# A change to a kernel

A Trainium2 kernel in raw Bass. Each change is traced through the code before it is run; then its result is given, and at the end why.

## The inputs

The reference program's inputs, by name, type and shape:

~~~text
x: float32 [16, 64, 128]
ctx_1024: float32 [16, 64, 128]
mask_BxS2_bk0: bool [16, 64]
L0_attn_x_proj_mu: float32 [128]
L0_attn_xl_w1: float32 [32, 128]
L0_attn_xl_w2: float32 [160, 32]
L0_attn_xl_b2: float32 [160]
L0_attn_x_out_w: float32 [128, 160]
L0_attn_x_bias: float32 [5, 128]
L0_attn_r_w: float32 [64, 128]
L0_attn_w_w1: float32 [64, 128]
L0_attn_w_w2: float32 [64, 64]
L0_attn_w_b: float32 [64]
L0_attn_k_w: float32 [64, 128]
L0_attn_v_w: float32 [128, 128]
L0_attn_g_w: float32 [128, 128]
L0_attn_bonus: float32 [4, 16]
L0_attn_gn_weight: float32 [128]
L0_attn_gn_bias: float32 [128]
L0_attn_o_w: float32 [128, 128]
L0_xattn_W_Q: float32 [128, 128]
L0_xattn_b_Q: float32 [128]
L0_xattn_W_K: float32 [128, 128]
L0_xattn_b_K: float32 [128]
L0_xattn_W_V: float32 [128, 128]
L0_xattn_b_V: float32 [128]
L0_xattn_W_O: float32 [128, 128]
L0_xattn_b_O: float32 [128]
L0_ffn_router_w1: float32 [128, 128]
L0_ffn_router_w2: float32 [128, 16]
L0_ffn_w1: float32 [16, 128, 256]
L0_ffn_w2: float32 [16, 128, 256]
L0_ffn_w3: float32 [16, 256, 128]
~~~

## The kernel

This version passes the check below. Parts that the changes do not touch are left out, as marked.

~~~python
from contextlib import ExitStack
import concourse.bass as bass
from concourse import mybir
F32 = mybir.dt.float32
BF16 = mybir.dt.bfloat16
U8 = mybir.dt.uint8
U32 = mybir.dt.uint32
F32R = mybir.dt.float32r
ALU = mybir.AluOpType
ACT = mybir.ActivationFunctionType
AX_X = mybir.AxisListType.X
P = 128
B, S, D = 16, 64, 128
NPAIR = B // 2
HP = NPAIR // 2
HT = HP * P
NH, DK, DV = 4, 16, 32
XH, XD = 16, 8
R = 32
E, DFF, CAP = 16, 256, 32
EG = 4
EPS = 1e-5
MASKED = -1e30
KRING = 2
WARM0 = 9
WRING = 4
ROWS = [0, 1]
GATHER = [(0, 0), (1, 0), (0, 1), (1, 1)]
GBANK = [2, 3, 4, 5]
GACT = [4] * (NPAIR // 2) + [3] * (NPAIR // 2)
AFTER = [dict(oT=6, proj=7, x2T=6, hr=7, lg=6), dict(oT=4, proj=5, x2T=4, hr=5, lg=7)]
TAIL = [dict(o=0, oT=2, proj=3, x1T=2, q=0), dict(o=7, oT=6, proj=7, x1T=6, q=7)]
TURN = [5] * 13 + [0, 1, 2]
LEVELS = [1, 2, 4, 8, 16, 32]
def decoder_kernel(nc, ap, cols, out):
    with ExitStack() as ctx:
        def sb(name, shape, dt=F32):
            return ctx.enter_context(nc.sbuf_tensor(name, shape, dt))
        def sem(name):
            return ctx.enter_context(nc.semaphore(name))
        def sbuf(stack):
            return lambda name, shape, dt=F32: stack.enter_context(nc.sbuf_tensor(name, shape, dt))
# ... lines 43 to 47 left out
        res = sb("res", [P, 2, HP, D])
        stats = sb("stats", [P, 2, HP, 6])
        mv = sb("mv", [P, 2, HP, 2])
        veps = sb("veps", [P, 2, HP])
        std = sb("std", [P, 2, HP])
        rstd = sb("rstd", [P, 2, HP])
        x1 = sb("x1", [P, 2, HP, D])
        x2 = sb("x2", [P, 2, HP, D])
        x3 = x1
# ... lines 57 to 132 left out
        def const(name):
            pack, rows, at, n = cols[name]
            return {"w0": w0, "wa": wa, "wb": wb, "cb": cb}[pack][0:rows, at:at + n]
        ident = const("ident")
        ps = ctx.enter_context(nc.psum_tensor("ps", [P, 8, 512], F32))
        def bank(hf, i):
            return ps[:, 4 * hf + i, :]
        ld_x, ld_w0, ld_wa, ld_xtm, ld_ctx, ld_wb = [sem(f"ld_x{hf}") for hf in range(2)], sem("ld_w0"), sem("ld_wa"), sem("ld_xtm"), sem("ld_ctx"), sem("ld_wb")
        ld_c, ld_e = sem("ld_c"), [sem(f"ld_e{q}") for q in range(2)]
        stored = sem("stored")
# ... lines 143 to 156 left out
        def _(sp):
            for hf in range(2):
                sp.dma_start(xT[:, 8 * hf:8 * hf + 8].rearrange("p b s -> p (b s)"), ap["xT"][:, HT * hf:HT * hf + HT]).then_inc(ld_x[hf], 16)
            sp.dma_start(ctxT[:].rearrange("p a b s -> p (a b s)"), ap["ctxT"]).then_inc(ld_ctx, 16)
            sp.dma_start(wb[:], ap["wb"]).then_inc(ld_wb, 16)
            sp.dma_start(cb[:], ap["cb"]).then_inc(ld_c, 16)
            sp.dma_start(key_mask[:], ap["key_mask"]).then_inc(ld_c, 16)
            sp.dma_start(x_tm[:], ap["x"].rearrange("(n a) s d -> (a s) n d", a=2)).then_inc(ld_xtm, 16)
            for k in range(E // 2):
                if 2 * k >= WRING:
                    sp.wait_ge(s["wl_done"], 2 * k - WRING + 2)
                at = 2 * k % WRING
                sp.dma_start(ew[:, at:at + 2].rearrange("p e w f -> p (e w f)"), ap["ew"][:, 2 * k * 3 * DFF:(2 * k + 2) * 3 * DFF]).then_inc(ld_e[k % 2], 16)
            for hf in range(2):
                sp.wait_ge(s["x3_done"], hf + 1)
                sp.dma_start(out[8 * hf:8 * hf + 8].rearrange("(n a) s d -> (a s) n d", a=2), x3[:, hf]).then_inc(stored, 16)
            sp.wait_ge(stored, 32)
        def token_delta(engine, hf):
            engine.wait_ge(ld_x[hf], 16)
            bs = slice(8 * hf, 8 * hf + 8)
            engine.tensor_tensor(delta[:, bs, 1:S], xT[:, bs, 0:S - 1], xT[:, bs, 1:S], ALU.subtract).then_inc(delta_done[hf], 1)
            engine.tensor_scalar(delta[:, bs, 0:1], xT[:, bs, 0:1], -1.0, None, ALU.mult).then_inc(delta_done[hf], 1)
        @block.tensor
        def _(pe):
            def stay_warm(n, b):
                for _ in range(n):
                    pe.matmul(ps[:, b, :], zeros[:, 0:P], zeros[:], start=True, stop=True)
# ... lines 184 to 205 left out
            def split(n, hf, w, b, at):
                src = shiftd[:, hf, n, :].rearrange("p (n a s) -> p a n s", a=2, s=S)
                for par in range(2):
                    mm = pe.matmul(bank(hf, b)[64 * par:64 * par + 64, at:at + HP * S], w, src[:, par],
                                   start=True, stop=True)
                return mm
# ... lines 212 to 237 left out
            def gates(hf):
                pe.wait_ge(shifted[hf], 5)
                for n in range(HP):
                    mm = pe.matmul(bank(hf, 0)[:, n * D:(n + 1) * D], shiftd[:, hf, 4, n * P:(n + 1) * P], const("g_wT"),
                                   start=True, stop=True)
                mm.then_inc(s["g_mm"], 1)
            def context_keys(hf):
                if hf == 0:
                    pe.wait_ge(ld_ctx, 16)
                    pe.wait_ge(ld_wb, 16)
                pe.wait_ge(s["expw_done"], hf + 1)
                for g in range(2):
                    for par in range(2):
                        mm = pe.matmul(bank(hf, 1)[64 * par:64 * par + 64, g * 256:(g + 1) * 256], const("W_K")[:, 64 * g:64 * g + 64],
                                       ctxT[:, HP * hf:HP * hf + HP, par, :], start=True, stop=True)
                mm.then_inc(s["kv_mm"], 1)
            def context_values(hf):
                pe.wait_ge(s["gate_done"], hf + 1)
                for b in range(8):
                    for hh in range(2):
                        mm = pe.matmul(bank(hf, 0)[64 * hh:64 * hh + 64, b * 64:b * 64 + 64], ctxT[:, HP * hf + b // 2, b % 2, :],
                                       const("W_V2")[:, hh * 64:hh * 64 + 64], start=True, stop=True)
                mm.then_inc(s["kv_mm"], 1)
# ... lines 261 to 292 left out
            for hf in range(2):
# ... lines 294 to 296 left out
                for q in range(HP):
                    if q % 2 == 1:
                        stay_warm(1, 1)
                    for h in range(NH):
                        for par in range(2):
                            rows = slice(64 * par, 64 * par + 64)
                            mm = pe.matmul(ps[:, TAIL[hf]["o"]][rows, q * D + h * DV:q * D + (h + 1) * DV], attT[rows, hf, q * NH + h, :],
                                           v_tm[rows, hf, q, h * DV:(h + 1) * DV], start=True, stop=True)
                mm.then_inc(s["o_mm"], 1)
            def transposes(b, src, signal):
                for q in range(HP):
                    mm = pe.transpose(ps[:, b, q * P:(q + 1) * P], src[:, q, :], ident)
                mm.then_inc(s[signal], 1)
            def project(hf, b, w):
                for q in range(HP):
                    mm = pe.matmul(ps[:, b, q * P:(q + 1) * P], oT[:, hf, q * P:(q + 1) * P], w, start=True, stop=True)
                mm.then_inc(s["proj_mm"], 1)
            for hf in range(2):
                stay_warm((24, 0)[hf], 1)
                pe.wait_ge(s["gout_done"], hf + 1)
                transposes(TAIL[hf]["oT"], gout[:, hf], "oT_mm")
                stay_warm(3, 1)
                pe.wait_ge(s["oT_done"], hf + 1)
                project(hf, TAIL[hf]["proj"], const("o_wT"))
            for hf in range(2):
                stay_warm((12, 0)[hf], 1)
                pe.wait_ge(s["x1_done"], hf + 1)
                transposes(TAIL[hf]["x1T"], x1[:, hf], "x1T_mm")
            for hf in range(2):
                pe.wait_ge(s["x1T_done"], hf + 1)
                src = xTn[:, hf, :].rearrange("p (n a s) -> p a n s", a=2, s=S)
                for g in range(2):
                    for par in range(2):
                        mm = pe.matmul(ps[64 * par:64 * par + 64, TAIL[hf]["q"], g * 256:(g + 1) * 256], const("W_Q")[:, 64 * g:64 * g + 64],
                                       src[:, par], start=True, stop=True)
                mm.then_inc(s["q_mm"], 1)
            pe.wait_ge(s["vhead_done"], 2)
            N2 = 2 * NPAIR
            def scores(i):
                q, g = i // 2, i % 2
                if i % NPAIR == 0:
                    pe.wait_ge(s["qdiag_done"], i // NPAIR + 1)
                if g == 0:
                    pe.wait_ge(s["khead_done"], q + 1)
                if i >= 2:
                    pe.wait_ge(s["scen_done"], i - 1)
                pe.matmul(ps[:, i % 2, :], qdiag[:, g, q, :], khead[:, g, q % KRING], start=True, stop=False)
                pe.matmul(ps[:, i % 2, :], const("parsel"), mask_row[:, q, None, :].broadcast_to([2, 8, S]),
                          start=False, stop=True).then_inc(s["s_mm"], 1)
            def weigh(i):
                q, g = i // 2, i % 2
                if i >= 2:
                    pe.wait_ge(s["pT_done"], i - 1)
                pe.wait_ge(s["prob_done"], i + 1)
                for c in range(4):
                    mm = pe.transpose(ps[:, 2 + i % 2, c * P:(c + 1) * P], prob[:, i % 2, c * P:(c + 1) * P], ident)
                mm.then_inc(s["pT_mm"], 1)
            def values(i):
                q, g = i // 2, i % 2
                pe.wait_ge(s["pT_done"], i + 1)
                if q >= 2 and g == 0:
                    pe.wait_ge(s["oatt_done"], q - 1)
                o = ps[:, 4 + q % 2, 0:288].rearrange("p (a c x) -> p a c x", a=2, c=8)
                for c in range(4):
                    mm = pe.matmul(o[:, :, 4 * g + c, :], probT[:, i % 2, c, :],
                                   vhead[:, q, :, 4 * g + c].rearrange("p a h x -> p a (h x)"), start=True, stop=True)
                mm.then_inc(s["pv_mm"], 1)
            def turn_outputs(hf):
                pe.wait_ge(s["oatt_done"], HP * hf + HP)
                transposes(AFTER[hf]["oT"], oatt[:, HP * hf:HP * hf + HP].rearrange("p n h d -> p n (h d)"), "oT_mm")
            def project_outputs(hf):
                pe.wait_ge(s["oT_done"], 2 + hf + 1)
                project(hf, AFTER[hf]["proj"], const("W_O"))
            def turn_x2(hf):
                pe.wait_ge(s["x2_done"], hf + 1)
                transposes(AFTER[hf]["x2T"], x2[:, hf], "x2T_mm")
            def router_hidden(hf):
                pe.wait_ge(s["x2T_done"], hf + 1)
                pe.matmul(ps[:, AFTER[hf]["hr"], :], const("router_w1"), xTn[:, hf, :], start=True, stop=True).then_inc(s["hr_mm"], 1)
            def router_logits(hf):
                pe.wait_ge(s["hr_done"], hf + 1)
                for second in range(2):
                    for g in range(4):
                        b = 2 * g + second
                        mm = pe.matmul(ps[2 * E * g:2 * E * g + 2 * E, AFTER[hf]["lg"], 0:S], const("router_w2")[:, (1 - second) * E:(3 - second) * E],
                                       hr[:, hf, b * S:(b + 1) * S], start=(second == 0), stop=(second == 1), skip_group_check=True)
                mm.then_inc(s["lg_mm"], 1)
            for i in range(N2 + 2):
                if i < N2:
                    scores(i)
                if 1 <= i < N2 + 1:
                    if i >= 14:
                        stay_warm(3, 6)
                    weigh(i - 1)
                if i >= 2:
                    values(i - 2)
                if i == 11:
                    turn_outputs(0)
                if i == 12:
# ... lines 396 to 398 left out
                if i == 17:
                    router_hidden(0)
            turn_outputs(1)
            stay_warm(3, 2)
            project_outputs(1)
            router_logits(0)
            stay_warm(18, 2)
            turn_x2(1)
            stay_warm(3, 2)
            router_hidden(1)
            def columns(hf):
                pe.wait_ge(s["lexp_done"], hf + 1)
                pe.wait_ge(s["dwgt_done"], hf + 1)
                b = AFTER[hf]["lg"]
                for eg in range(4):
                    pe.matmul(ps[:, b, 128 + eg * 8:136 + eg * 8], didx[:, hf, EG * eg:EG * eg + EG, :].rearrange("p e j -> p (e j)"),
                              const("bsel8b"), start=True, stop=True)
                    mm = pe.matmul(ps[:, b, 192 + eg * 8:200 + eg * 8], dwgt[:, hf, EG * eg:EG * eg + EG, :].rearrange("p e j -> p (e j)"),
                                   const("bsel8"), start=True, stop=True)
                mm.then_inc(s["col_mm"], 1)
            def row(q):
                if q % HP == 0:
                    pe.wait_ge(s["didx_done"], q // HP + 1)
                if q >= 2:
                    pe.wait_ge(s["pick_done"], q - 1)
                pe.matmul(ps[:, ROWS[q % 2], :], const("bsel")[:, (q % HP) * P:(q % HP + 1) * P],
                          didx[:, q // HP].rearrange("p e j -> p (e j)"), start=True, stop=True).then_inc(s["row_mm"], 1)
            def gather(q):
# ... lines 427 to 430 left out
                for k, (par, part) in enumerate(GATHER):
                    rows = slice(64 * par, 64 * par + 64)
                    if q >= 1:
                        if k < GACT[q - 1]:
                            pe.wait_ge(s["xg_act"], sum(GACT[:q - 1]) + k + 1)
                        else:
                            pe.wait_ge(s["xg_dve"], q - NPAIR // 2)
                    if k == 0:
                        stay_warm(1, GBANK[0])
# ... lines 440 to 462 left out
            pe.wait_ge(s["xg_act"], sum(GACT))
            pe.wait_ge(s["xg_dve"], NPAIR // 2)
            stay_warm(2, 0)
            def three(out_ps, w_at, rhs_h, rhs_l, first, last):
                w_h, w_l = wh[:, w_at[0], w_at[1], w_at[2]], wl[:, w_at[0], w_at[1], w_at[2]]
                pe.matmul(out_ps, w_h, rhs_h, start=first, stop=False)
                pe.matmul(out_ps, w_h, rhs_l, start=False, stop=False)
                return pe.matmul(out_ps, w_l, rhs_h, start=False, stop=last)
            def up(e):
                pe.wait_ge(s["wl_done"], e + 1)
                for f in range(2):
                    fs = slice(f * P, (f + 1) * P)
                    r_h, r_l = (x[:, e].rearrange("p b j -> p (b j)") for x in (xh, xl))
                    if e >= 1:
                        pe.wait_ge(s["sg_done"], 2 * (e - 1) + f + 1)
                    three(ps[:, 2 * f, :], (e % 3, 0, fs), r_h, r_l, True, True).then_inc(s["gate_mm"], 1)
                    if e >= 1:
                        pe.wait_ge(s["hid_done"], 2 * (e - 1) + f + 1)
                    three(ps[:, 2 * f + 1, :], (e % 3, 1, fs), r_h, r_l, True, True).then_inc(s["up_mm"], 1)
            def down(e):
                if e >= 1:
                    pe.wait_ge(s["yT_done"], e)
                for f in range(2):
                    pe.wait_ge(s["hl_done"], 2 * e + f + 1)
                    mm = three(ps[:, 4, :], (e % 3, 2, slice(f * P, (f + 1) * P)), hid_h[:, e % 2, f, :], hid_l[:, e % 2, f, :], f == 0, f == 1)
                mm.then_inc(s["y_mm"], 1)
            def turn(k):
                eg, t = k // 4, k % 4
                pe.wait_ge(s["yT_done"], EG * eg + EG)
                if 1 <= k <= 12:
                    pe.wait_ge(s["y_done"], k)
                for b in range(4):
                    mm = pe.transpose(ps[:, TURN[k], b * P:(b + 1) * P],
                                      yT[:, eg % 2, 4 * t + b].rearrange("p e j -> p (e j)"), ident)
                mm.then_inc(s["yTT_mm"], 1)
            def put(k):
                eg, t = k // 4, k % 4
                if k < 12:
                    pe.wait_ge(s["y_done"], k + 1)
                elif k % 2 == 0:
                    pe.wait_ge(s["y_done"], 13 + (k - 12) // 2)
                else:
                    pe.wait_ge(s["y_act"], 1 + (k - 12) // 2)
                if k == 0:
                    pe.wait_ge(s["pcol_done"], 2)
                if k % 2 == 0:
                    pe.wait_ge(s["place_done"], k // 2 + 1)
                for b in range(4):
                    bb = 4 * t + b
                    q, par = bb // 2, bb % 2
                    mm = pe.matmul(ps[64 * par:64 * par + 64, 6 + q // HP, (q % HP) * D:(q % HP + 1) * D], place[:, eg, bb, :], y[:, k % 4, b, :],
                                   start=(eg == 0 and q % HP == 0), stop=(eg == 3), skip_group_check=True)
                mm.then_inc(s["moe_mm"], 1)
# ... lines 516 to 520 left out
                if e >= 5:
                    turn(e - 5)
                if e >= 1:
                    down(e - 1)
                if e == 1:
                    columns(1)
            for k in range(12, 16):
                turn(k)
            for k in range(11, 16):
                put(k)
        @block.gpsimd
        def _(pool):
            done = [0]
            def link(ins):
                done[0] += 1
                ins.then_inc(pool_chain, 1)
                pool.wait_ge(pool_chain, done[0])
            for t in (kbonus, kdecay):
                pool.memset(t[:], 0.0).then_inc(s["zeroed"], 1)
            pool.memset(minus_half[:], -0.5).then_inc(s["eps_done"], 1)
            pool.memset(eps[:], EPS).then_inc(s["eps_done"], 1)
            token_delta(pool, 1)
            xh = xT[:].rearrange("p (f b) s -> p f (b s)", f=2)
# ... lines 544 to 551 left out
            for lv in range(5):
                n = LEVELS[lv]
                for hf in range(2):
# ... lines 555 to 562 left out
                    tot = total[lv][:, hf].rearrange("p g (b two) -> p g b two", two=2)
                    pool.tensor_tensor(total[lv + 1][:, hf], tot[:, :, :, 0], tot[:, :, :, 1], ALU.mult).then_inc(s["upd_t"], 1)
                    pool.wait_ge(s["upd_t"], 2 * lv + hf + 1)
                    for par in range(2):
# ... lines 567 to 577 left out
            for hf in range(2):
                half_gate = gate_t[:, hf].rearrange("p (q d) -> p q d", d=D)
                pool.wait_ge(s["ghalf_done"], hf + 1)
                pool.tensor_tensor(gate[:, hf].rearrange("p (q d) -> p q d", d=D), half_gate,
                                   const("gnw")[:, None, :].broadcast_to([P, HP, D]), ALU.mult).then_inc(s["gw_done"], 1)
                pool.wait_ge(s["gw_done"], hf + 1)
                pool.tensor_tensor(half_gate, half_gate, const("gnb")[:, None, :].broadcast_to([P, HP, D]), ALU.mult).then_inc(s["gb_done"], 1)
            pool.wait_ge(s["eps_done"], 2)
            def inverse_deviation(k, hf):
                pool.wait_ge(s["veps_done"], 2 * (k - 1) + hf + 1)
                pool.tensor_tensor(rstd[:, hf], veps[:, hf], minus_half[:], ALU.pow).then_inc(s["rstd_done"], 1)
            for hf in range(2):
                pool.wait_ge(s["kc_done"], hf + 1)
                for q in range(HP):
                    if hf == 0 and q == KRING:
                        for h2 in range(2):
                            pool.wait_ge(s["x1T_mm"], h2 + 1)
                            pool.tensor_tensor(x1[:, h2], x1[:, h2], const("b_O")[:, None, :].broadcast_to([P, HP, D]), ALU.add).then_inc(s["x1b_done"], 1)
                    if HP * hf + q >= KRING:
                        pool.wait_ge(s["s_mm"], 2 * (HP * hf + q - KRING) + 2)
                    for g in range(2):
                        kq = kc[:, hf, g, q, None, :].broadcast_to([P, 8, S])
                        mm = pool.tensor_tensor(khead[:, g, q % KRING], kq, const("hm8")[:, :, None].broadcast_to([P, 8, S]), ALU.mult)
                    mm.then_inc(s["khead_done"], 1)
            for hf in range(2):
                inverse_deviation(1, hf)
                pool.wait_ge(s["x2h_done"], hf + 1)
                pool.tensor_tensor(x2l[:, hf], x2[:, hf], x2h[:, hf].bitcast(F32), ALU.subtract).then_inc(s["x2l_done"], 1)
            def rest_of_weights(e):
                pool.wait_ge(s["wh_done"], e + 1)
                pool.tensor_tensor(wl[:, e % 3], ew[:, e % WRING], wh[:, e % 3].bitcast(F32), ALU.subtract).then_inc(s["wl_done"], 1)
            for hf in range(2):
                pool.wait_ge(s["topw_done"], hf + 1)
                pool.tensor_tensor(dwgt[:, hf], topw[:, hf, None, :].broadcast_to([P, E, CAP]),
                                   const("hme")[:, :, None].broadcast_to([P, E, CAP]), ALU.mult).then_inc(s["dwgt_done"], 1)
            for e in range(E):
                rest_of_weights(e)
                if 5 <= e < 13:
                    eg, hf = (e - 5) // 2, (e - 5) % 2
                    pool.wait_ge(s["eq_done"], e - 4)
                    pl = place[:, eg, 8 * hf:8 * hf + 8, :]
                    pool.tensor_tensor(pl, pl, pcol[:, hf, 1, eg, :, None].broadcast_to([P, 8, S]), ALU.mult).then_inc(s["place_done"], 1)
            for hf in range(2):
                inverse_deviation(2, hf)
        @block.scalar
        def _(act):
            done = [0]
            def link(ins):
                done[0] += 1
                ins.then_inc(act_chain, 1)
                act.wait_ge(act_chain, done[0])
# ... lines 629 to 634 left out
            for hf in range(2):
                act.wait_ge(s["mix_mm"], 2 * hf + 1)
                act.activation(mixA[:, hf, :], bank(hf, 1), ACT.Tanh, bias=const("xl_b2")).then_inc(s["mixA_done"], 1)
                act.wait_ge(s["mix_mm"], 2 * hf + 2)
                act.activation(mixB[:, hf, :], bank(hf, 2), ACT.Tanh, bias=const("xl_b24")).then_inc(s["mixB_done"], 1)
            act.wait_ge(ld_wa, 16)
            for hf in range(2):
# ... lines 642 to 660 left out
            def decays(hf):
                act.wait_ge(s["w2_mm"], hf + 1)
                act.activation(expw[:, hf, :], bank(hf, 1)[:, 0:HP * S], ACT.Exp, bias=const("w_b")).then_inc(s["expw_done"], 1)
                act.wait_ge(s["expw_done"], hf + 1)
                for h in range(NH):
                    tt = total[0][:, hf].rearrange("p (q h) s -> p q h s", h=NH)[:, :, h, :]
                    mm = act.activation(tt, expw[:, hf, :].rearrange("p (q s) -> p q s", s=S), ACT.Exp, scale=-1.0)
                mm.then_inc(s["tot_ready"], 1)
# ... lines 669 to 698 left out
            for hf in range(2):
                act.wait_ge(s["gvar_done"], hf + 1)
                act.activation(gstd[:, hf], gvar[:, hf], ACT.Sqrt, bias=eps[:], scale=1.0 / DV).then_inc(s["gstd_done"], 1)
            def copy_T(dst, hf, b, mm_sem, k, done_sem):
                act.wait_ge(s[mm_sem], k)
                act.activation(dst[:, hf, :], ps[:, b, :], ACT.Copy).then_inc(s[done_sem], 1)
            for hf in range(2):
                copy_T(oT, hf, TAIL[hf]["oT"], "oT_mm", hf + 1, "oT_done")
            for hf in range(2):
                act.wait_ge(s["var_done"], hf + 1)
                act.activation(std[:, hf], mv[:, hf, :, 1], ACT.Sqrt, bias=eps[:]).then_inc(s["std_done"], 1)
            for hf in range(2):
                copy_T(xTn, hf, TAIL[hf]["x1T"], "x1T_mm", hf + 1, "x1T_done")
            act.wait_ge(s["const_done"], 1)
            act.wait_ge(s["zeroed"], 4)
            def queries(hf):
                act.wait_ge(s["q_mm"], hf + 1)
                for g in range(2):
                    for par in range(2):
                        rows = slice(64 * par, 64 * par + 64)
                        mm = act.activation(qdiag[rows, g, HP * hf:HP * hf + HP, 64 * par:64 * par + 64],
                                            ps[rows, TAIL[hf]["q"], 256 * g:256 * g + 256].rearrange("p (q s) -> p q s", s=S),
                                            ACT.Identity, bias=bqs[rows, g:g + 1], scale=XD ** -0.5)
                mm.then_inc(s["qdiag_done"], 1)
            queries(0)
            N2 = 2 * NPAIR
            for i in range(N2 + 1):
                if i == 12:
                    copy_T(oT, 0, AFTER[0]["oT"], "oT_mm", 3, "oT_done")
                if i < N2:
# ... lines 729 to 737 left out
                        act.wait_ge(s["pv_mm"], i - 2)
                    act.activation(probT[:, (i - 1) % 2].rearrange("p c q -> p (c q)"), ps[:, 2 + (i - 1) % 2, :], ACT.Copy).then_inc(s["pT_done"], 1)
            def router_tanh(hf):
                act.wait_ge(s["hr_mm"], hf + 1)
                act.activation(hr[:, hf, :], ps[:, AFTER[hf]["hr"], :], ACT.Tanh, scale=0.5).then_inc(s["th_done"], 1)
            def round_x2(hf):
                act.wait_ge(s["x2_done"], hf + 1)
                act.activation(x2h[:, hf], x2[:, hf], ACT.Copy).then_inc(s["x2h_done"], 1)
            def router_exp(hf):
                act.wait_ge(s["lmax_done"], hf + 1)
                act.activation(lexp[:, hf, :], ps[:, AFTER[hf]["lg"], 0:S], ACT.Exp, bias=lmax[:, hf:hf + 1], scale=0.5,
                               accum_out=lsum[:, hf:hf + 1]).then_inc(s["lexp_done"], 1)
            def round_weights(e):
                act.wait_ge(ld_e[e // 2 % 2], 16 * (e // 4 + 1))
                if e >= 3:
                    act.wait_ge(s["y_mm"], e - 2)
                act.activation(wh[:, e % 3], ew[:, e % WRING], ACT.Copy).then_inc(s["wh_done"], 1)
            def gathered(q):
                for k in range(GACT[q]):
                    par, part = GATHER[k]
                    act.wait_ge(s["xg_mm"], 4 * q + k + 1)
                    act.activation((xh, xl)[part][:, :, 2 * q + par, :], ps[:, GBANK[k], :].rearrange("p (e j) -> p e j", e=E),
                                   ACT.Copy).then_inc(s["xg_act"], 1)
# ... lines 761 to 794 left out
            act.wait_ge(s["yTT_mm"], 14)
            act.wait_ge(s["moe_mm"], 10)
            act.activation(y[:, 1].rearrange("p b d -> p (b d)"), ps[:, TURN[13], :], ACT.Copy).then_inc(s["y_act"], 1)
            act.wait_ge(s["yTT_mm"], 16)
            act.wait_ge(s["moe_mm"], 12)
            act.activation(y[:, 3].rearrange("p b d -> p (b d)"), ps[:, TURN[15], :], ACT.Copy).then_inc(s["y_act"], 1)
        @block.vector
        def _(dve):
            done = [0]
            def link(ins):
                done[0] += 1
                ins.then_inc(dve_chain, 1)
                dve.wait_ge(dve_chain, done[0])
# ... lines 808 to 812 left out
            for hf in range(2):
                dve.wait_ge(delta_done[hf], 2)
                dve.scalar_tensor_tensor(lerp[:, hf, :], dh[:, hf], const("mu"), xh[:, hf], ALU.mult, ALU.add).then_inc(s["lerp_done"], 1)
            link(dve.memset(attT[:], 0.0))
            dve.wait_ge(ld_c, 32)
# ... lines 818 to 820 left out
            for n in range(5):
                for hf in range(2):
                    dve.wait_ge(s["x2_mm"], 2 * n + hf + 1)
                    dve.scalar_tensor_tensor(shiftd[:, hf, n, :], bank(hf, slot[n]), const("x_bias")[:, n:n + 1], dh[:, hf],
                                             ALU.add, ALU.mult).then_inc(s["muls_done"], 1)
                dve.wait_ge(s["muls_done"], 2 * n + 1)
                dve.tensor_tensor(shiftd[:, 0, n, :], shiftd[:, 0, n, :], xh[:, 0], ALU.add).then_inc(shifted[0], 1)
            for hf in range(2):
                dve.wait_ge(s["r_mm"], hf + 1)
                rps = bank(hf, 3)[:, 0:HP * S].rearrange("p (q s) -> p q s", s=S)
                dve.tensor_tensor(rdecay[:, hf].rearrange("p (q h) s -> p q h s", h=NH), rps[:, :, None, :].broadcast_to([P, HP, NH, S]),
                                  const("hm4")[:, None, :, None].broadcast_to([P, HP, NH, S]), ALU.mult).then_inc(s["rx_ready"], 1)
            def gate_of(hf):
                dve.wait_ge(s["gate_t_done"], hf + 1)
                dve.scalar_tensor_tensor(gate[:, hf, :], gate_t[:, hf, :], 1.0, bank(hf, 0), ALU.add, ALU.mult).then_inc(s["gate_done"], 1)
            def context_values(hf):
                if hf == 0:
                    dve.wait_ge(pool_chain, 2)
                dve.wait_ge(s["kv_mm"], 2 + hf + 1)
                for hh in range(2):
                    rows = slice(64 * hh, 64 * hh + 64)
                    dst = vhead[rows, HP * hf:HP * hf + HP, :, :, hh, 0:XD].rearrange("p n a c x -> p (n a) c x")
                    mm = dve.tensor_tensor(dst, bank(hf, 0)[rows].rearrange("p (b c x) -> p b c x", c=8, x=XD),
                                           const("b_V")[rows].rearrange("p (c x) -> p c x", c=8)[:, None].broadcast_to([64, 8, 8, XD]), ALU.add)
                mm.then_inc(s["vhead_done"], 1)
            dve.wait_ge(ld_wb, 16)
            masks = const("masks").bitcast(U32).rearrange("p (l n) -> p l n", l=7)
            for step in range(7):
                n = LEVELS[max(step - 1, 0)]
                for hf in range(2):
# ... lines 851 to 853 left out
                    src = bank(hf, 2 + step % 2).rearrange("p (g b n) -> p g b n", g=HP * NH, n=n)
                    dve.copy_predicated(dst, msk, src).then_inc(s["att_done"], 1)
                    if 1 <= step <= 5:
                        lv = step - 1
# ... lines 858 to 864 left out
                        tt = total[lv][:, hf].rearrange("p g (b two) -> p g b two", two=2)[:, :, :, 0]
                        dve.tensor_tensor(rd, rd, tt[:, :, :, None].broadcast_to([P, HP * NH, S // (2 * n), n]), ALU.mult).then_inc(s["upd_r"], 1)
                if step == 2:
                    gate_of(0)
# ... lines 869 to 873 left out
            for hf in range(2):
# ... lines 875 to 877 left out
                dve.scalar_tensor_tensor(gcen[:, hf], gsum[:, hf, :, None].broadcast_to([P, HP * NH, DV]), -1.0 / DV, o,
                                         ALU.mult, ALU.add).then_inc(s["gcen_done"], 1)
            for hf in range(2):
                dve.wait_ge(s["gsq_done"], hf + 1)
                dve.reduce_sum(gvar[:, hf], gsq[:, hf], AX_X).then_inc(s["gvar_done"], 1)
            for hf in range(2):
                dve.wait_ge(s["gw_done"], hf + 1)
                gc = gcen[:, hf].rearrange("p g v -> p (g v)")
                dve.tensor_tensor(gc, gc, gate[:, hf, :], ALU.mult).then_inc(s["gcw_done"], 1)
            for hf in range(2):
                dve.wait_ge(s["gstd_done"], hf + 1)
# ... lines 889 to 895 left out
            def residual(k, hf, b, other):
                link(dve.tensor_tensor(res[:, hf], ps[:, b].rearrange("p (q d) -> p q d", q=HP), other, ALU.add))
                for q in range(HP):
                    mm = dve.bn_stats(stats[:, hf, q, :], res[:, hf, q, :])
                link(mm)
                for q in range(HP):
                    mm = dve.bn_aggr(mv[:, hf, q, :], stats[:, hf, q, :])
                if k == 0:
                    mm.then_inc(s["var_done"], 1)
                    return
                link(mm)
                dve.tensor_scalar(veps[:, hf], mv[:, hf, :, 1], EPS, None, ALU.add).then_inc(s["veps_done"], 1)
            def normalise(k, hf, dst, signal):
                if k == 0:
                    dve.wait_ge(s["std_done"], hf + 1)
                    link(dve.reciprocal(rstd[:, hf], std[:, hf]))
                else:
                    dve.wait_ge(s["rstd_done"], 2 * (k - 1) + hf + 1)
                for q in range(HP):
                    mm = dve.tensor_scalar(dst[:, hf, q, :], res[:, hf, q, :], mv[:, hf, q, 0:1], rstd[:, hf, q:q + 1],
                                           ALU.subtract, ALU.mult)
                mm.then_inc(s[signal], 1)
            dve.wait_ge(ld_xtm, 16)
            for hf in range(2):
                dve.wait_ge(s["proj_mm"], hf + 1)
                residual(0, hf, TAIL[hf]["proj"], x_tm[:, HP * hf:HP * hf + HP, :])
            for hf in range(2):
                normalise(0, hf, x1, "x1_done")
            def divide(q):
                dve.wait_ge(s["pv_mm"], 2 * q + 2)
                for par in range(2):
                    rows = slice(64 * par, 64 * par + 64)
                    o = ps[rows, 4 + q % 2, 144 * par:144 * par + 144].rearrange("p (h x) -> p h x", x=XD + 1)
                    mm = dve.reciprocal(oden[rows, q % 2], o[:, :, XD])
                link(mm)
                for par in range(2):
                    rows = slice(64 * par, 64 * par + 64)
                    o = ps[rows, 4 + q % 2, 144 * par:144 * par + 144].rearrange("p (h x) -> p h x", x=XD + 1)
                    mm = dve.tensor_tensor(oatt[rows, q], o[:, :, 0:XD], oden[rows, q % 2, :, None].broadcast_to([64, XH, XD]), ALU.mult)
                mm.then_inc(s["oatt_done"], 1)
            def residual_x1(hf):
                dve.wait_ge(s["proj_mm"], 2 + hf + 1)
                dve.wait_ge(s["x1b_done"], hf + 1)
                residual(1, hf, AFTER[hf]["proj"], x1[:, hf])
            for i in range(2 * NPAIR):
# ... lines 941 to 945 left out
                if i >= 2:
                    dve.wait_ge(s["prob_done"], i - 1)
                dve.tensor_tensor(scen[:, i % 2], sc, smax[:, i % 2, :, None].broadcast_to([P, 8, S]), ALU.subtract).then_inc(s["scen_done"], 1)
                if i >= 4 and i % 2 == 0:
                    divide(i // 2 - 2)
# ... lines 951 to 954 left out
            def router_gate(hf):
                dve.wait_ge(s["th_done"], hf + 1)
                dve.scalar_tensor_tensor(hr[:, hf, :], hr[:, hf, :], 1.0, ps[:, AFTER[hf]["hr"], :], ALU.add, ALU.mult).then_inc(s["hr_done"], 1)
            def router_max(hf):
                dve.wait_ge(s["lg_mm"], hf + 1)
                link(dve.tensor_reduce(lmax[:, hf:hf + 1], ps[:, AFTER[hf]["lg"], 0:S], AX_X, ALU.max))
                dve.tensor_scalar(lmax[:, hf:hf + 1], lmax[:, hf:hf + 1], -0.5, None, ALU.mult).then_inc(s["lmax_done"], 1)
            def router_softmax(hf):
                dve.wait_ge(s["lexp_done"], hf + 1)
                link(dve.reciprocal(lrec[:, hf:hf + 1], lsum[:, hf:hf + 1]))
                link(dve.tensor_scalar(pr[:, hf, 0], lexp[:, hf, :], lrec[:, hf:hf + 1], None, ALU.mult))
            def best_eight(hf, k):
                k8 = slice(8 * k, 8 * k + 8)
                link(dve.max(topv[:, hf, k8], pr[:, hf, k % 2]))
                link(dve.max_index(topi[:, hf, k8], topv[:, hf, k8], pr[:, hf, k % 2]))
                if k < CAP // 8 - 1:
                    link(dve.match_replace(pr[:, hf, (k + 1) % 2], topv[:, hf, k8], pr[:, hf, k % 2], -1.0))
            def positions(hf):
                link(dve.tensor_copy(topf[:, hf], topi[:, hf]))
                dve.tensor_tensor(didx[:, hf], topf[:, hf, None, :].broadcast_to([P, E, CAP]),
                                  const("hme")[:, :, None].broadcast_to([P, E, CAP]), ALU.mult).then_inc(s["didx_done"], 1)
            def weight_sum(hf):
                return dve.reduce_sum(tsum[:, hf:hf + 1], topv[:, hf], AX_X)
            def weight_sum_guard(hf):
                return dve.tensor_scalar(tsum[:, hf:hf + 1], tsum[:, hf:hf + 1], 1e-9, None, ALU.add)
            def weight_sum_inverse(hf):
                return dve.reciprocal(tsum[:, hf:hf + 1], tsum[:, hf:hf + 1])
            def normalised_weights(hf):
                dve.tensor_scalar(topw[:, hf], topv[:, hf], tsum[:, hf:hf + 1], None, ALU.mult).then_inc(s["topw_done"], 1)
            def columns(hf):
                dve.wait_ge(s["col_mm"], hf + 1)
                dve.tensor_copy(pcol[:, hf].rearrange("p a g b -> p a (g b)"),
                                ps[:, AFTER[hf]["lg"], 128:256].rearrange("p (a x) -> p a x", a=2)[:, :, 0:32]).then_inc(s["pcol_done"], 1)
            def gathered(q):
                par, part = GATHER[3]
                dve.wait_ge(s["xg_mm"], 4 * q + 4)
                dve.tensor_copy((xh, xl)[part][:, :, 2 * q + par, :], ps[:, GBANK[3], :].rearrange("p (e j) -> p e j", e=E)).then_inc(s["xg_dve"], 1)
            def make_pick(q):
                dve.wait_ge(s["row_mm"], q + 1)
                if q >= 2:
                    dve.wait_ge(s["xg_mm"], 4 * (q - 1))
                dve.tensor_scalar(pick[:, q % 2, :], ps[:, ROWS[q % 2], :], const("tcol"), None, ALU.is_equal).then_inc(s["pick_done"], 1)
# ... lines 997 to 1031 left out
            def copy_y(k):
                dve.wait_ge(s["yTT_mm"], k + 1)
                if k >= 4:
                    dve.wait_ge(s["moe_mm"], k - 3)
                dve.tensor_copy(y[:, k % 4].rearrange("p b d -> p (b d)"), ps[:, TURN[k], :]).then_inc(s["y_done"], 1)
            for e in range(E):
                for f in range(2):
                    dve.wait_ge(s["sg_done"], 2 * e + f + 1)
                    dve.wait_ge(s["up_mm"], 2 * e + f + 1)
                    if e >= 1:
                        dve.wait_ge(s["hl_done"], 2 * (e - 1) + f + 1)
                    dve.tensor_tensor(hid[:, f, :], sg[:, f, :], ps[:, 2 * f + 1, :], ALU.mult).then_inc(s["hid_done"], 1)
                for f in range(2):
                    dve.wait_ge(s["hh_done"], 2 * e + f + 1)
                    dve.tensor_tensor(hid_l[:, e % 2, f, :], hid[:, f, :], hid_h[:, e % 2, f, :].bitcast(F32), ALU.subtract).then_inc(s["hl_done"], 1)
                if e == 2:
                    for hf in range(2):
# ... lines 1049 to 1064 left out
def kernel(**inputs):
# ... lines 1066 to 1071 left out
    def put(pack, name, a):
        a = np.asarray(a)
        a = a.reshape(a.shape[0], -1)
        full = np.zeros((P, a.shape[1]), a.dtype)
        full[:a.shape[0]] = a
        cols[name] = (pack, a.shape[0], sum(x.shape[1] for x in packs[pack]), a.shape[1])
        packs[pack].append(full)
# ... lines 1079 to 1112 left out
    put("wb", "b_Q", np.tile(i["xattn_b_Q"].reshape(2, 64), (1, 2)).T)
    put("wb", "b_K", np.tile(i["xattn_b_K"].reshape(2, 64), (1, 2)).T)
# ... lines 1115 to 1133 left out
        src = tok[:, None]
# ... lines 1135 to 1151 left out
    ap = {k: nc.dram_tensor("in_" + k, v.shape, mybir.dt.from_np(v.dtype), kind="ExternalInput").ap() for k, v in arrays.items()}
    out = nc.dram_tensor("out_0", (B, S, D), F32, kind="ExternalOutput").ap()
# ... lines 1154 to 1157 left out
~~~

## The check

Each version is built for the chip and then run in the instruction-level simulator with its race detector on. The run must end, and the outputs must be finite and agree with the reference within bounds. A version can fail by a data race, a semaphore race, a deadlock, NaN or inf, wrong values, a read of memory that it has not written, or a refusal by the build. The simulator fills memory that was never written with NaN and refuses most reads of bytes that still belong to an earlier tile.

## Change 1, to the kernel above

~~~diff
--- before.py
+++ after.py
@@ -29,7 +29,7 @@
 GBANK = [2, 3, 4, 5]
 GACT = [4] * (NPAIR // 2) + [3] * (NPAIR // 2)
 AFTER = [dict(oT=6, proj=7, x2T=6, hr=7, lg=6), dict(oT=4, proj=5, x2T=4, hr=5, lg=7)]
-TAIL = [dict(o=0, oT=2, proj=3, x1T=2, q=0), dict(o=7, oT=6, proj=7, x1T=6, q=7)]
+TAIL = [dict(o=0, oT=2, proj=3, x1T=2, q=3), dict(o=7, oT=6, proj=7, x1T=6, q=7)]
 TURN = [5] * 13 + [0, 1, 2]
 LEVELS = [1, 2, 4, 8, 16, 32]
 def decoder_kernel(nc, ap, cols, out):
@@ -167,10 +167,11 @@
                     sp.wait_ge(s["wl_done"], 2 * k - WRING + 2)
                 at = 2 * k % WRING
                 sp.dma_start(ew[:, at:at + 2].rearrange("p e w f -> p (e w f)"), ap["ew"][:, 2 * k * 3 * DFF:(2 * k + 2) * 3 * DFF]).then_inc(ld_e[k % 2], 16)
-            for hf in range(2):
-                sp.wait_ge(s["x3_done"], hf + 1)
-                sp.dma_start(out[8 * hf:8 * hf + 8].rearrange("(n a) s d -> (a s) n d", a=2), x3[:, hf]).then_inc(stored, 16)
-            sp.wait_ge(stored, 32)
+            for u in range(4):
+                sp.wait_ge(s["x3_done"], 2 * u + 2)
+                sp.dma_start(out[4 * u:4 * u + 4].rearrange("(n a) s d -> (a s) n d", a=2),
+                             x3[:, u // 2, 2 * (u % 2):2 * (u % 2) + 2]).then_inc(stored, 16)
+            sp.wait_ge(stored, 64)
         def token_delta(engine, hf):
             engine.wait_ge(ld_x[hf], 16)
             bs = slice(8 * hf, 8 * hf + 8)
@@ -303,8 +304,10 @@
                             mm = pe.matmul(ps[:, TAIL[hf]["o"]][rows, q * D + h * DV:q * D + (h + 1) * DV], attT[rows, hf, q * NH + h, :],
                                            v_tm[rows, hf, q, h * DV:(h + 1) * DV], start=True, stop=True)
                 mm.then_inc(s["o_mm"], 1)
-            def transposes(b, src, signal):
+            def transposes(b, src, signal, pairs_of=None, before=0):
                 for q in range(HP):
+                    if pairs_of:
+                        pe.wait_ge(s[pairs_of], before + q + 1)
                     mm = pe.transpose(ps[:, b, q * P:(q + 1) * P], src[:, q, :], ident)
                 mm.then_inc(s[signal], 1)
             def project(hf, b, w):
@@ -320,8 +323,7 @@
                 project(hf, TAIL[hf]["proj"], const("o_wT"))
             for hf in range(2):
                 stay_warm((12, 0)[hf], 1)
-                pe.wait_ge(s["x1_done"], hf + 1)
-                transposes(TAIL[hf]["x1T"], x1[:, hf], "x1T_mm")
+                transposes(TAIL[hf]["x1T"], x1[:, hf], "x1T_mm", "x1_done", HP * hf)
             for hf in range(2):
                 pe.wait_ge(s["x1T_done"], hf + 1)
                 src = xTn[:, hf, :].rearrange("p (n a s) -> p a n s", a=2, s=S)
@@ -334,8 +336,8 @@
             N2 = 2 * NPAIR
             def scores(i):
                 q, g = i // 2, i % 2
-                if i % NPAIR == 0:
-                    pe.wait_ge(s["qdiag_done"], i // NPAIR + 1)
+                if i % NPAIR < 2:
+                    pe.wait_ge(s["qdiag_done"], 2 * (i // NPAIR) + g + 1)
                 if g == 0:
                     pe.wait_ge(s["khead_done"], q + 1)
                 if i >= 2:
@@ -368,8 +370,7 @@
                 pe.wait_ge(s["oT_done"], 2 + hf + 1)
                 project(hf, AFTER[hf]["proj"], const("W_O"))
             def turn_x2(hf):
-                pe.wait_ge(s["x2_done"], hf + 1)
-                transposes(AFTER[hf]["x2T"], x2[:, hf], "x2T_mm")
+                transposes(AFTER[hf]["x2T"], x2[:, hf], "x2T_mm", "x2_done", HP * hf)
             def router_hidden(hf):
                 pe.wait_ge(s["x2T_done"], hf + 1)
                 pe.matmul(ps[:, AFTER[hf]["hr"], :], const("router_w1"), xTn[:, hf, :], start=True, stop=True).then_inc(s["hr_mm"], 1)
@@ -386,7 +387,7 @@
                     scores(i)
                 if 1 <= i < N2 + 1:
                     if i >= 14:
-                        stay_warm(3, 6)
+                        stay_warm(2, 6)
                     weigh(i - 1)
                 if i >= 2:
                     values(i - 2)
@@ -402,7 +403,7 @@
             stay_warm(3, 2)
             project_outputs(1)
             router_logits(0)
-            stay_warm(18, 2)
+            stay_warm(15, 2)
             turn_x2(1)
             stay_warm(3, 2)
             router_hidden(1)
@@ -524,10 +525,15 @@
                     down(e - 1)
                 if e == 1:
                     columns(1)
-            for k in range(12, 16):
-                turn(k)
-            for k in range(11, 16):
-                put(k)
+            put(11)
+            turn(12)
+            turn(13)
+            put(12)
+            turn(14)
+            put(13)
+            turn(15)
+            put(14)
+            put(15)
         @block.gpsimd
         def _(pool):
             done = [0]
@@ -583,8 +589,8 @@
                 pool.wait_ge(s["gw_done"], hf + 1)
                 pool.tensor_tensor(half_gate, half_gate, const("gnb")[:, None, :].broadcast_to([P, HP, D]), ALU.mult).then_inc(s["gb_done"], 1)
             pool.wait_ge(s["eps_done"], 2)
-            def inverse_deviation(k, hf):
-                pool.wait_ge(s["veps_done"], 2 * (k - 1) + hf + 1)
+            def inverse_deviation(hf):
+                pool.wait_ge(s["veps_done"], hf + 1)
                 pool.tensor_tensor(rstd[:, hf], veps[:, hf], minus_half[:], ALU.pow).then_inc(s["rstd_done"], 1)
             for hf in range(2):
                 pool.wait_ge(s["kc_done"], hf + 1)
@@ -600,7 +606,7 @@
                         mm = pool.tensor_tensor(khead[:, g, q % KRING], kq, const("hm8")[:, :, None].broadcast_to([P, 8, S]), ALU.mult)
                     mm.then_inc(s["khead_done"], 1)
             for hf in range(2):
-                inverse_deviation(1, hf)
+                inverse_deviation(hf)
                 pool.wait_ge(s["x2h_done"], hf + 1)
                 pool.tensor_tensor(x2l[:, hf], x2[:, hf], x2h[:, hf].bitcast(F32), ALU.subtract).then_inc(s["x2l_done"], 1)
             def rest_of_weights(e):
@@ -617,8 +623,6 @@
                     pool.wait_ge(s["eq_done"], e - 4)
                     pl = place[:, eg, 8 * hf:8 * hf + 8, :]
                     pool.tensor_tensor(pl, pl, pcol[:, hf, 1, eg, :, None].broadcast_to([P, 8, S]), ALU.mult).then_inc(s["place_done"], 1)
-            for hf in range(2):
-                inverse_deviation(2, hf)
         @block.scalar
         def _(act):
             done = [0]
@@ -704,9 +708,11 @@
                 act.activation(dst[:, hf, :], ps[:, b, :], ACT.Copy).then_inc(s[done_sem], 1)
             for hf in range(2):
                 copy_T(oT, hf, TAIL[hf]["oT"], "oT_mm", hf + 1, "oT_done")
-            for hf in range(2):
-                act.wait_ge(s["var_done"], hf + 1)
+            def deviation(k, hf):
+                act.wait_ge(s["var_done"], k + hf + 1)
                 act.activation(std[:, hf], mv[:, hf, :, 1], ACT.Sqrt, bias=eps[:]).then_inc(s["std_done"], 1)
+            for hf in range(2):
+                deviation(0, hf)
             for hf in range(2):
                 copy_T(xTn, hf, TAIL[hf]["x1T"], "x1T_mm", hf + 1, "x1T_done")
             act.wait_ge(s["const_done"], 1)
@@ -719,7 +725,7 @@
                         mm = act.activation(qdiag[rows, g, HP * hf:HP * hf + HP, 64 * par:64 * par + 64],
                                             ps[rows, TAIL[hf]["q"], 256 * g:256 * g + 256].rearrange("p (q s) -> p q s", s=S),
                                             ACT.Identity, bias=bqs[rows, g:g + 1], scale=XD ** -0.5)
-                mm.then_inc(s["qdiag_done"], 1)
+                    mm.then_inc(s["qdiag_done"], 1)
             queries(0)
             N2 = 2 * NPAIR
             for i in range(N2 + 1):
@@ -741,7 +747,7 @@
                 act.wait_ge(s["hr_mm"], hf + 1)
                 act.activation(hr[:, hf, :], ps[:, AFTER[hf]["hr"], :], ACT.Tanh, scale=0.5).then_inc(s["th_done"], 1)
             def round_x2(hf):
-                act.wait_ge(s["x2_done"], hf + 1)
+                act.wait_ge(s["x2_done"], HP * hf + HP)
                 act.activation(x2h[:, hf], x2[:, hf], ACT.Copy).then_inc(s["x2h_done"], 1)
             def router_exp(hf):
                 act.wait_ge(s["lmax_done"], hf + 1)
@@ -798,6 +804,8 @@
             act.wait_ge(s["yTT_mm"], 16)
             act.wait_ge(s["moe_mm"], 12)
             act.activation(y[:, 3].rearrange("p b d -> p (b d)"), ps[:, TURN[15], :], ACT.Copy).then_inc(s["y_act"], 1)
+            for hf in range(2):
+                deviation(2, hf)
         @block.vector
         def _(dve):
             done = [0]
@@ -900,21 +908,20 @@
                 link(mm)
                 for q in range(HP):
                     mm = dve.bn_aggr(mv[:, hf, q, :], stats[:, hf, q, :])
-                if k == 0:
+                if k != 1:
                     mm.then_inc(s["var_done"], 1)
                     return
                 link(mm)
                 dve.tensor_scalar(veps[:, hf], mv[:, hf, :, 1], EPS, None, ALU.add).then_inc(s["veps_done"], 1)
             def normalise(k, hf, dst, signal):
-                if k == 0:
-                    dve.wait_ge(s["std_done"], hf + 1)
+                if k != 1:
+                    dve.wait_ge(s["std_done"], k + hf + 1)
                     link(dve.reciprocal(rstd[:, hf], std[:, hf]))
                 else:
-                    dve.wait_ge(s["rstd_done"], 2 * (k - 1) + hf + 1)
+                    dve.wait_ge(s["rstd_done"], hf + 1)
                 for q in range(HP):
-                    mm = dve.tensor_scalar(dst[:, hf, q, :], res[:, hf, q, :], mv[:, hf, q, 0:1], rstd[:, hf, q:q + 1],
-                                           ALU.subtract, ALU.mult)
-                mm.then_inc(s[signal], 1)
+                    dve.tensor_scalar(dst[:, hf, q, :], res[:, hf, q, :], mv[:, hf, q, 0:1], rstd[:, hf, q:q + 1],
+                                      ALU.subtract, ALU.mult).then_inc(s[signal], 1)
             dve.wait_ge(ld_xtm, 16)
             for hf in range(2):
                 dve.wait_ge(s["proj_mm"], hf + 1)
~~~

### Trace

1. Hunks in order.
 - `TAIL[0]["q"]` goes from 0 to 3, a PSUM bank.
 - SP stores: four DMAs, waits on `x3_done` 2, 4, 6, 8, final `stored` 64.
 - `transposes` gains per-pair waits, used for `x1_done` and `x2_done`.
 - `scores` waits on `qdiag_done` for i%8 of 0 and 1.
 - `stay_warm` counts fall: 3 to 2 (bank 6), 18 to 15 (bank 2).
 - The PE tail interleaves `turn(12..15)` and `put(11..15)`.
 - Pool: `inverse_deviation(hf)` only, and the k=2 calls are gone.
 - ACT: `deviation(k, hf)` with k=2 calls at the end; `qdiag_done` per g; `round_x2` waits `HP * hf + HP`.
 - DVE: `residual` and `normalise` treat k=2 like k=0; `normalise` increments per q.

2. Bank 3 as the query bank of half 0. Its previous content is `project(0, 3, ...)`, read by `residual(0, 0, 3, ...)`. Can the query matmuls overwrite it too early? They follow `pe.wait_ge(s["x1T_done"], 1)`. That needs `x1T_mm` 1, which needs `x1_done` 4, which comes from `normalise(0, 0)`, issued after `residual(0, 0)` was linked. Bank 3 is free.

3. Next writer of bank 3: `weigh(1)` writes `ps[:, 2 + i % 2]`, bank 3, at loop i=2. `queries(0)` reads bank 3 for g=0 and g=1. PE has already passed `scores(1)`, whose wait is 2*0+1+1 = 2, and the second `qdiag_done` increment is on the last g=1 activation. ACT is strict FIFO, so the unmarked par=0 activation is covered. `weigh(0)` writes bank 2, whose last reader was the half-0 `copy_T` of x1T, covered by `x1T_done`.

4. With the per-g signal, `scores(0)` starts once g=0 is done and writes bank 0 while ACT still reads g=1. At bank 0 for q this would collide; the queries are now in bank 3. Does an older reader of bank 0 remain? The half-0 `o` was read for `gcen`, upstream of `gcw_done`, `gout_done`, the oT transpose and x1. Context values there are covered by `vhead_done` 2. No reader remains.

5. `qdiag_done` counts: `queries(0)` gives 1, 2; `queries(1)` (its call is in left-out lines) gives 3, 4. Waits: i=0 asks 1, i=1 asks 2, i=8 asks 3, i=9 asks 4. i=2..7 read pairs 1..3 already covered. `queries(1)` reads bank 7; the next writer of bank 7 is the half-0 output projection, after i=11's `turn_outputs(0)`, hence after the wait for 4.

6. `x1_done`: eight increments, half 0 gives 1..4, half 1 gives 5..8. PE waits 4*hf+q+1: 1..4, then 5..8. Each transpose reads only `src[:, q, :]`. Could Pool's in-place `x1` add overtake the later pairs? It waits `x1T_mm` h2+1, set by the fourth transpose, so all four pairs are written and read. DVE's `residual_x1` waits `x1b_done`.

7. `x2_done`: the same counting. `round_x2` reads the whole half and waits 4 or 8; correct. `x2l` waits `x2h_done`. Does `turn_x2` overwrite its bank earlier than before? The last reader of bank 6 (or 4) was the `copy_T` of oT; even the first `x2_done` of that half is after `residual(1, hf)`, after `proj_mm`, after `oT_done`. Closed by `pe.wait_ge(s["oT_done"], 2 + hf + 1)`.

8. `var_done`: `residual(0, ·)` gives 1, 2; `residual(2, ·)` gives 3, 4. `deviation(0, hf)` waits 1, 2; `deviation(2, hf)` waits 3, 4. `std_done` gives 1..4; `normalise` waits 1, 2 for k=0 and 3, 4 for k=2. The calls with k=2 lie in left-out lines; the removed `inverse_deviation(2, hf)` shows that number in use. `rstd_done` now reaches only 2, and k=1 waits 1, 2.

9. Reuse of small buffers. `std` is rewritten by ACT after `var_done` 3, which DVE raises long after its linked k=0 reciprocal read it. `mv` rewritten for k=1 follows `std_done` 2, so ACT's k=0 reads are over. `rstd` is written by DVE for k=2 after DVE waited on Pool's k=1 write, and the k=1 readers precede the linked instructions of `residual(2, hf)`, whose waits cover them. The new reciprocal is wrapped in `link`, so the scalar-pointer read after it is fresh. That matters: the Trainium skill's VectorE page says such a same-engine read without a wait is stale.

10. Does ACT's late `deviation` block anything? It stands after both `y_act` increments, so `put(13)` and `put(15)` do not need it. DVE's k=2 residual needs only `moe_mm`, which PE produces. No cycle. `eps` was already used by earlier Sqrt activations.

11. PE tail by hand. `put(11)`: `y_done` 12, also what `turn(12)` asks. `turn(12)` writes bank 5 after copy 11; `yTT_mm` 13. `turn(13)` writes bank 0; 14. `put(12)` asks `y_done` 13 and `place_done` 7: copy 12 needs `yTT_mm` 13 and `moe_mm` 9, both met. `turn(14)` bank 1; 15. `put(13)` asks `y_act` 1: ACT needs 14 and `moe_mm` 10, met. `turn(15)` bank 2; 16. `put(14)` asks `y_done` 14: copy 14 needs 15 and `moe_mm` 11, met. `put(15)` asks `y_act` 2: needs 16 and 12, met. The calls `copy_y(12)` and `copy_y(14)` sit in left-out lines.

12. Bank and slot reuse in that tail. Banks 0, 1, 2 held gate and up results of e=15; `turn(12)` waits `yT_done` 16, after `down(15)`, after `hl_done`, so their readers have finished. Slots `y[:, 0..3]` are rewritten only after `moe_mm` 9, 10, 11, 12, that is, after puts 8..11. Put order is still ascending, so any partial `moe_mm` threshold keeps its meaning, and accumulation starts only at eg=0.

13. Stores. u=0: batches 0..3, pairs 0, 1 of half 0, after 2 increments. u=1: batches 4..7, `x3[:, 0, 2:4]`, after 4. u=3: batches 12..15, `x3[:, 1, 2:4]`, after 8. Shapes are [128, 2, 128] on both sides. DVE writes other pairs meanwhile, disjoint bytes. `stored` is waited only at the full 64. `x3` aliases `x1`, whose readers ended with the k=1 residual.

14. Warm matmuls: fewer of them, same banks; no wait removed with them. `zeros` products feed nothing.

15. Weighing: every printed wait has been renumbered to match its increments. The remaining risk is a left-out wait on `x1_done`, `x2_done`, `x3_done` or `var_done` still using old counts. The riskiest new access is `scores(0)` and `weigh(1)` beside `queries(0)` in bank 3, closed by `pe.wait_ge(s["qdiag_done"], 2 * (i // NPAIR) + g + 1)`. The forecast is a pass.

Verdict before the run: it passes the check (chance of passing: 90 in 100).

### Result

The version passed the check.

## Why change 1 passed

A near version failed with a data race:

~~~text
PsumBankConflict: PSUM bank conflict (core 0): PE WRITE(ps) and the earlier Activation READ(ps) both use PSUM bank 0, partitions 0-31, and nothing orders them: the earlier instruction is Activation instruction #57 and engine PE is only synchronized with Activation instructions through #56.
Prior Instruction I-1827 : ACT Activation out=[dt.float32@qdiag_set+1024:[[2048, 64], [128, 4], [1, 64]]] in=[dt.float32@ps_set+256:[[4096, 64], [1, 256]], dt.float32@bqs_set+1:[[2, 64], [1, 1]], 0.3535533905932738, 0] func=ActivationFunctionType.Identity 
[cut]
~~~

From that version to this one:

~~~diff
--- before.py
+++ after.py
@@ -30,5 +30,5 @@
 GACT = [4] * (NPAIR // 2) + [3] * (NPAIR // 2)
 AFTER = [dict(oT=6, proj=7, x2T=6, hr=7, lg=6), dict(oT=4, proj=5, x2T=4, hr=5, lg=7)]
-TAIL = [dict(o=0, oT=2, proj=3, x1T=2, q=0), dict(o=7, oT=6, proj=7, x1T=6, q=7)]
+TAIL = [dict(o=0, oT=2, proj=3, x1T=2, q=3), dict(o=7, oT=6, proj=7, x1T=6, q=7)]
 TURN = [5] * 13 + [0, 1, 2]
 LEVELS = [1, 2, 4, 8, 16, 32]
~~~

The tight spot is the start of attention for half 0. `mm.then_inc(s["qdiag_done"], 1)` now fires once per g, so `scores(0)`, waiting for `qdiag_done` 1, can write bank 0 while ScalarE still runs the g=1 activations of `queries(0)`.

In the near version those activations read bank 0. The message shows it: the ACT read starts at `ps_set+256` and writes `qdiag_set+1024`, which is g=1, par=0. PE is ordered only through Activation #56, likely the last g=0 activation, and the g=1 one is #57. The unnamed PE write is likely `scores(0)`. The rule that two engines may not use one bank and quadrant unordered comes from the message, and the Trainium skill's PSUM page states the same.

`q=3` in `TAIL` moves the query product to bank 3. Its old content, the half-0 projection, was read by the linked add in `residual(0, 0, ...)`, upstream of `x1_done`, `x1T_mm` and `x1T_done`, for which the query matmuls wait. The next writer of bank 3 is `weigh(1)`, after `scores(1)` has waited for `qdiag_done` 2, hence after the last g=1 read. Before the change, bank 0 was safe because the only increment followed both g.

The trace in hindsight. The forecast was right. Step 4 decided it by naming the bank 0 overlap that the near run reports; step 3 cleared bank 3. Step 15 is false in part: it says the access of "`scores(0)` and `weigh(1)`" is "closed by" the `qdiag_done` wait. For `scores(0)` that wait asks only 1 and stood in the failing near version; `q=3` protects it, and the wait for 2 covers `weigh(1)`, not `scores(0)`. Steps 5, 7, 8, 10 and 11 rested partly on left-out calls; the pass settles, for the simulator, that the unseen waits and calls fit the new counts. It settles nothing about a chip, not run.

To carry over. When one completion signal is split so that a consumer starts after the first part, check that the consumer's first write does not fall in the PSUM bank which the later parts still read, and recheck the next writer of any bank chosen instead.
